# A change to a kernel

A Trainium2 kernel in raw Bass. Each change is traced through the code before it is run; then its result is given, and at the end why.

## The inputs

From the reference program:

~~~python
kernel_name = 'mk_dlrm_tower_d1_rec_r8_f4e223'
~~~

The reference program's inputs, by name, type and shape:

~~~text
r_dense_features: float32 [512, 128]
ids: int32 [512, 26]
tbl_0: float32 [1000, 128]
tbl_1: float32 [1250, 128]
tbl_2: float32 [1000, 128]
tbl_3: float32 [125000, 128]
tbl_4: float32 [1000, 128]
tbl_5: float32 [12500, 128]
tbl_6: float32 [1000, 128]
tbl_7: float32 [1000, 128]
tbl_8: float32 [1000, 128]
tbl_9: float32 [1000, 128]
tbl_10: float32 [1250, 128]
tbl_11: float32 [1000, 128]
tbl_12: float32 [1000, 128]
tbl_13: float32 [1250, 128]
tbl_14: float32 [1000, 128]
tbl_15: float32 [12500, 128]
tbl_16: float32 [12500, 128]
tbl_17: float32 [1250, 128]
tbl_18: float32 [12500, 128]
tbl_19: float32 [1000, 128]
tbl_20: float32 [1250, 128]
tbl_21: float32 [1250, 128]
tbl_22: float32 [1250, 128]
tbl_23: float32 [1250, 128]
tbl_24: float32 [1000, 128]
tbl_25: float32 [12500, 128]
W_top1: float32 [607, 512]
b_top1: float32 [512]
W_top2: float32 [512, 256]
b_top2: float32 [256]
W_top3: float32 [256, 1]
~~~

## The kernel

This version passes the check below.

~~~python
from contextlib import ExitStack
import concourse.bass as bass
from concourse import mybir
F32 = mybir.dt.float32
F32R = mybir.dt.float32r
I16 = mybir.dt.int16
I32 = mybir.dt.int32
U32 = mybir.dt.uint32
ALU = mybir.AluOpType
ACT = mybir.ActivationFunctionType
P = 128
HOT = (0, 2, 4, 6, 7, 8, 9, 11, 12, 14, 19, 24)
FULL, SHORT = 104, 13
APART = 7
def diagonal_at(row, chunk, n):
    if row < FULL:
        return APART * row + 1 + chunk
    i = row - FULL
    return (n + 1) * i + (APART, APART + SHORT * (n + 1), 2 * APART)[chunk]
def cold_fields(F):
    return [f for f in range(F) if f not in HOT]
def dlrm_tower(nc, ids, hot_ids, dense, hot_tables, tables, w1_in, w2_in, vec_in, scratch, out):
    B, F = ids.shape
    D = dense.shape[0]
    N = F + 1
    T = B // P
    COLD = cold_fields(F)
    S = len(HOT)
    C = -(-tables[HOT[0]].shape[0] // P)
    H1, H2 = w1_in.shape[2], w2_in.shape[2]
    O1, O2 = H1 // P, H2 // P
    Q = 4
    G = P // Q
    NQ = N * Q
    R = FULL + SHORT
    assert D == P and T == 4 and N == 27 and H1 == B and O2 == 2
    assert S % 2 == 0 and all(-(-tables[f].shape[0] // P) == C for f in HOT)
    SPLITS = 4
    groups = [COLD[i:i + 4] for i in range(0, len(COLD), 4)]
    NG = len(groups)
    TABLES = 5
    RINGS = 3
    GANGS = 4
    SPAN = G // GANGS
    REPACKS = 4
    PAIRS = S // 2
    WHOLE = PAIRS - 2
    MIDDLE = B // 2
    halved = [(p, h) for h in (0, 1) for p in range(WHOLE, PAIRS)]
    picks = [(2 * p + i, c, None) for p in range(WHOLE) for c in range(C) for i in (0, 1)]
    picks += [(2 * p + i, c, h) for p, h in halved for c in range(C) for i in (0, 1)]
    used_at = {u: n + 1 for n, u in enumerate(picks)}
    in_rounds = [(2 * p, None) for p in range(WHOLE)] + [(2 * p, h) for p, h in halved]
    made = [(s, c, h) for s, h in in_rounds for c in range(C - (1 if s else 2))]
    made_at = {u: n + 1 for n, u in enumerate(made)}
    by_act = [(s, c, h) for s, h in in_rounds for c in range(C - (1 if s else 2), C)]
    act_at = {u: n + 1 for n, u in enumerate(by_act)}
    kept = [(s, None) for s in range(2 * WHOLE)] + [(2 * p + i, h) for p, h in halved for i in (0, 1)]
    kept_at = {u: n + 1 for n, u in enumerate(kept)}
    BEHIND = {(1, 3): 0, (1, 7): 1, (2, 7): 2, (3, 3): 3, (3, 7): 4, (4, 3): 5, (4, 7): 6, (5, 7): 7}
    EARLY = len(BEHIND)
    assert list(BEHIND.values()) == list(range(EARLY)) and EARLY == 2 * NG and PAIRS == 6 and S % SPLITS == 0
    PARTS = [4, 4] + [2] * (S - 2)
    lows = [(s, i) for i in range(4) for s in (0, 1)]
    lows += [(2 * p + s, i) for p in range(1, PAIRS) for i in range(2) for s in (0, 1)]
    low_at = {u: n + 1 for n, u in enumerate(lows)}
    LOW_BEHIND = {0: (0, 0, 2, 2, 3, 4, 5, 5)}
    LOW_BEHIND.update({p: (0, 1, 3, 4) for p in range(1, WHOLE - 1)})
    LOW_BEHIND.update({WHOLE - 1: (0, 1, 3, 4, 5, 6), WHOLE: (1, 2), WHOLE + 1: (2, 3, 4, 5)})
    LEAD = 4
    HALVES = 2
    IN_HALVES = 4
    highs = [(s, i) for p in range(IN_HALVES // 2) for i in range(HALVES) for s in (2 * p, 2 * p + 1)]
    highs += [(s, None) for s in range(IN_HALVES, S)]
    hi_at = {u: n + 1 for n, u in enumerate(highs)}
    WARM = 12
    IDS_FIRST = (2, 4, S)
    AHEAD = 3
    with ExitStack() as ctx:
        def sb(name, shape, dt):
            return ctx.enter_context(nc.sbuf_tensor(name, shape, dt))
        def ps(name, shape, dt):
            return ctx.enter_context(nc.psum_tensor(name, shape, dt))
        def sem(name):
            return ctx.enter_context(nc.semaphore(name))
        ids_i = sb("ids_i", [P, T, F], I32)
        ids_bc = sb("ids_bc", [P, S, B], I16)
        ident = sb("ident", [P, P], F32)
        row_of = sb("row_of", [P, C], F32)
        row_of_i = sb("row_of_i", [P, C], I32)
        dense_t = sb("dense_t", [P, B], F32)
        rows = sb("rows", [P, RINGS, len(COLD), D], F32)
        table = sb("table", [P, TABLES, C, D], F32)
        table_hi = sb("table_hi", [P, SPLITS, C, D], F32R)
        table_lo = sb("table_lo", [P, SPLITS, C, D], F32R)
        one_hot = sb("one_hot", [P, C, 2, B], F32R)
        vecs_t = sb("vecs_t", [P, T, G, N, Q], F32)
        gram_s = sb("gram_s", [P, 2, N, G], F32)
        pairs = sb("pairs", [R, 2, Q, 3 * G], F32)
        w1 = sb("w1", [P, 5, H1], F32)
        w2 = sb("w2", [P, O1, H2], F32)
        vec = sb("vec", [P, O1 + 2 * O2], F32)
        h1 = sb("h1", [P, 2, O1, P], F32)
        square = h1[:].rearrange("p t o b -> p t (o b)")
        h2 = sb("h2", [P, 2, O2, P], F32)
        y = sb("y", [1, P, T], F32)
        first_ids = ids_bc[0:2, 0, :]
        first_ids_f = one_hot[0:2, C - 1, 0, :]
        chosen = one_hot[0:2, C - 1, 1, 0:2 * P].rearrange("k (s p) -> k s p", s=2)
        turned = [ps(f"turned{i}", [P, 4, P], F32) for i in range(2)]
        gram = [ps(f"gram{i}", [P, 4 * P], F32) for i in range(GANGS)]
        acc = [ps(f"acc{i}", [P, B], F32) for i in range(2)]
        ids_landed = sem("ids_landed")
        hot_ids_landed = [sem(f"hot_ids_landed{i}") for i in range(len(IDS_FIRST))]
        table_landed = [sem(f"table_landed{s}") for s in range(S)]
        half_landed = [sem(f"half_landed{s}") for s in range(2)]
        dense_landed = sem("dense_landed")
        w1_landed = sem("w1_landed")
        rest_landed = sem("rest_landed")
        group_landed = [[sem(f"group_landed{t}_{j}") for j in range(NG)] for t in range(T)]
        ident_zero = sem("ident_zero")
        chosen_ready = sem("chosen_ready")
        first_ids_ready = sem("first_ids_ready")
        ids_spread = sem("ids_spread")
        ids_kept_act = sem("ids_kept_act")
        ids_kept_dve = sem("ids_kept_dve")
        ident_ready = sem("ident_ready")
        iota_ready = sem("iota_ready")
        rows_ready = sem("rows_ready")
        tried = sem("tried")
        hi_ready = sem("hi_ready")
        lo_ready = sem("lo_ready")
        hot_dve = sem("hot_dve")
        hot_square = sem("hot_square")
        hot_act = sem("hot_act")
        hot_used = sem("hot_used")
        hot_kept = sem("hot_kept")
        dense_kept = sem("dense_kept")
        group_turned = sem("group_turned")
        group_kept_act = sem("group_kept_act")
        group_kept_dve = sem("group_kept_dve")
        gram_ready = sem("gram_ready")
        moved_act = sem("moved_act")
        moved_dve = sem("moved_dve")
        written = [sem(f"written{t}") for t in range(T)]
        repacked = [sem(f"repacked{t}") for t in range(T)]
        w1_ready = sem("w1_ready")
        acc_ready = sem("acc_ready")
        acc_kept = sem("acc_kept")
        out_written = sem("out_written")
        def one(t):
            return [("one", t, o) for o in range(O1)]
        def rest(t):
            return [("two", t, 0), ("two", t, 1), ("three", t, 0)]
        work = []
        for k in range(0, 2 * GANGS, 2):
            work += [("pick", k // GANGS, 2 * (k % GANGS) + n) for n in range(4)]
            work += [("gram", k // GANGS, k % GANGS), ("gram", k // GANGS, k % GANGS + 1)]
        work += [("turn", 2, 0), ("turn", 2, 1), ("one", 0, 0), ("turn", 2, 2), ("one", 0, 1), ("turn", 2, 3), ("one", 0, 2)]
        work += [("gram", 2, 0), ("one", 0, 3), ("gram", 2, 1), ("two", 0, 0), ("gram", 2, 2), ("two", 0, 1), ("gram", 2, 3)]
        work += [("turn", 3, 0), ("three", 0, 0)] + one(1)
        work += [("turn", 3, 1), ("two", 1, 0), ("turn", 3, 2), ("two", 1, 1), ("turn", 3, 3), ("three", 1, 0)]
        work += [("gram", 3, 0), ("gram", 3, 1), ("one", 2, 0), ("gram", 3, 2), ("gram", 3, 3)] + one(2)[1:]
        work += [("dense", T - 1, o) for o in range(O1)] + rest(2)[:2] + one(3)[:1] + rest(2)[2:] + one(3)[1:] + rest(3)
        layers = [u for u in work if u[0] in ("one", "two", "three")]
        acc_number = {u: n for n, u in enumerate(layers)}
        in_turn = [u for u in layers if u[:2] != ("one", T - 1)]
        follows = {u: in_turn[n - 2] for n, u in enumerate(in_turn) if n >= 2}
        def layer_bank(kind, t, o):
            if (kind, t) == ("one", T - 1):
                return turned[o][:].rearrange("d k b -> d (k b)")[:, 0:P] if o < 2 else gram[o - 2][:, 0:P]
            return acc[in_turn.index((kind, t, o)) % 2][:, 0:P]
        def hot_bank(s, h):
            bank = turned[s % 2][:].rearrange("d k b -> d (k b)") if s // 2 % 2 == 0 else acc[s % 2][:]
            return bank if h is None else bank[:, 0:MIDDLE]
        def hot_columns(s, h):
            return slice(0, B) if h is None else slice(MIDDLE * (s // 2 % 2), MIDDLE * (s // 2 % 2) + MIDDLE)
        def hot_samples(h):
            return slice(0, B) if h is None else slice(MIDDLE * h, MIDDLE * (h + 1))
        def two_of_hots(s, c, h):
            return one_hot[:, c, :, hot_columns(s, h)]
        def one_of_hots(s, c, h):
            return one_hot[:, c, s % 2, hot_columns(s, h)]
        def place_before(s, h):
            if h is None:
                return (s - 2, None)
            return (s - 2 if s // 2 == WHOLE else s - 4, None) if h == 0 else (s, 0)
        def slots(t, first, count):
            return vecs_t[:, t, :, first:first + count, :].rearrange("d g n s -> d n g s")
        def group_bank(t, j):
            n = group_number(t, j)
            return gram[n % 4][:].rearrange("p (k b) -> p k b", k=4) if n < EARLY else turned[n % 2][:]
        def group_number(t, j):
            return NG * t + j
        def gram_bank(g):
            return gram[g % GANGS][:, 0:SPAN * N].rearrange("p (i m) -> p m i", m=N)
        def gram_place(g):
            t, k = divmod(g, GANGS)
            return gram_s[:, t % 2, :, SPAN * k:SPAN * k + SPAN]
        def load_hot_ids(queue, i):
            a, b = (0, *IDS_FIRST)[i:i + 2]
            src = hot_ids[a:b, :].rearrange("(o s) b -> o s b", o=1).to_broadcast([P, b - a, B])
            queue.dma_start(ids_bc[:, a:b, :], src).then_inc(hot_ids_landed[i], 16)
        def write(queue, t, samples):
            queue.wait_ge(moved_act, GANGS // 2 * (t + 1))
            queue.wait_ge(moved_dve, GANGS // 2 * (t + 1))
            for s in samples:
                queue.dma_start(scratch[t, s], gram_s[G * s:G * s + G, t % 2, :, :].rearrange("p m g -> p (m g)")
                                ).then_inc(written[t], 16)
        def every(t, apart, first, count, units):
            flat = scratch[t].rearrange("s n x -> s (n x)")[:, first * G:(first + apart * count) * G]
            return flat.rearrange("s (n x) -> n s x", n=count)[:, :, 0:units * G]
        def repack(queue, t, parts):
            queue.wait_ge(written[t], 16 * Q)
            if t >= 2:
                queue.wait_ge(acc_ready, acc_number["one", t - 2, O1 - 1] + 1)
            for part in parts:
                if part == 0:
                    to = pairs[0:FULL, t % 2, :, :]
                    src = every(t, APART, 1, FULL, 3)
                else:
                    c = part - 1
                    to = pairs[FULL:R, t % 2, :, c * G:c * G + G]
                    src = every(t, N + 1, diagonal_at(FULL, c, N), SHORT, 1)
                queue.dma_start(to, src).then_inc(repacked[t], 16)
        block = ctx.enter_context(nc.Block())
        @block.sync
        def _(sp):
            def load_table(s):
                if s >= TABLES:
                    sp.wait_ge(lo_ready, low_at[s - TABLES, PARTS[s - TABLES] - 1])
                sp.dma_start(table[:, s % TABLES, :, :],
                             hot_tables[:, s * C:(s + 1) * C, :]).then_inc(table_landed[s], 16)
            half = C // HALVES
            for s in (0, 1):
                sp.dma_start(table[:, s, 0:half, :], hot_tables[:, s * C:s * C + half, :]).then_inc(half_landed[s], 16)
            for s in (0, 1):
                sp.dma_start(table[:, s, half:C, :], hot_tables[:, s * C + half:s * C + C, :]).then_inc(table_landed[s], 16)
            for s in range(2, S):
                if s >= AHEAD:
                    sp.wait_ge(table_landed[s - AHEAD], 16)
                load_table(s)
                if s == 2:
                    load_hot_ids(sp, 1)
                if s == 3:
                    load_hot_ids(sp, 2)
                if s == 5:
                    sp.dma_start(dense_t[:], dense).then_inc(dense_landed, 16)
            sp.dma_start(w1[:], w1_in).then_inc(w1_landed, 16)
            sp.dma_start(w2[:], w2_in).then_inc(rest_landed, 16)
            sp.dma_start(vec[:], vec_in).then_inc(rest_landed, 16)
            for t in range(T):
                write(sp, t, (0, 1))
                repack(sp, t, (0, 1) if t == T - 1 else range(REPACKS))
            sp.wait_ge(acc_kept, len(layers))
            sp.dma_start(out.rearrange("(a b) o -> a (b o)", a=1),
                         y[:].rearrange("a p t -> a (p t)")).then_inc(out_written, 16)
            sp.wait_ge(out_written, 16)
        @block.gpsimd
        def _(pool):
            pool.memset(ident[:], 0.0).then_inc(ident_zero, 1)
            pool.iota(row_of_i[:], pattern=[[1, C]], base=0, channel_multiplier=C).then_inc(iota_ready, 1)
            pool.wait_ge(ident_zero, 1)
            pool.affine_select(out=ident[:], in_=ident[:], compare_op=ALU.not_equal, fill=1.0, base=0,
                               pattern=[[-1, P]], channel_multiplier=1).then_inc(ident_ready, 1)
            pool.wait_ge(ids_landed, 16)
            for t in range(T):
                for j, group in enumerate(groups):
                    if t >= RINGS:
                        pool.wait_ge(group_turned, group_number(t - RINGS, j) + 1)
                    for f in group:
                        pool.indirect_dma_start(
                            rows[:, t % RINGS, COLD.index(f), :], None, tables[f],
                            bass.IndirectOffsetOnAxis(ap=ids_i[:, t, f:f + 1].bitcast(U32), axis=0),
                        ).then_inc(group_landed[t][j], 16)
        @block.vector
        def _(dve):
            dve.wait_ge(iota_ready, 1)
            nc.vector.tensor_copy(row_of[:], row_of_i[:]).then_inc(rows_ready, 1)
            dve.wait_ge(rows_ready, 1)
            dve.wait_ge(ident_ready, 1)
            nc.vector.tensor_copy(chosen, ident[0:2, 0:2].rearrange("k (s o) -> k s o", o=1).to_broadcast([2, 2, P])
                                  ).then_inc(chosen_ready, 1)
            dve.wait_ge(hot_ids_landed[0], 16)
            nc.vector.tensor_copy(first_ids_f, first_ids).then_inc(first_ids_ready, 1)
            dve.wait_ge(ids_spread, 2)
            nc.vector.tensor_copy(ids_bc[:, 1, :], acc[1][:]).then_inc(ids_kept_dve, 1)
            def ids_there(s):
                if s == 0:
                    dve.wait_ge(ids_kept_act, 1)
                    dve.wait_ge(ids_kept_dve, 1)
                if s in IDS_FIRST:
                    dve.wait_ge(hot_ids_landed[(0, *IDS_FIRST).index(s)], 16)
            def one_hots_made(p, c, h):
                if p:
                    s, was = place_before(2 * p, h)
                    dve.wait_ge(hot_used, used_at[s + 1, c, was])
                nc.vector.tensor_scalar(two_of_hots(2 * p, c, h), ids_bc[:, 2 * p:2 * p + 2, hot_samples(h)], row_of[:, c:c + 1],
                                        None, ALU.is_equal).then_inc(hot_dve, 1)
            def low_part(s, i):
                if s < IN_HALVES:
                    dve.wait_ge(hi_ready, hi_at[s, i * HALVES // PARTS[s]])
                elif i == 0:
                    dve.wait_ge(hi_ready, hi_at[s, None])
                    if s >= SPLITS:
                        dve.wait_ge(hot_used, used_at[s - SPLITS, C - 1, None])
                cs = slice(i * C // PARTS[s], (i + 1) * C // PARTS[s])
                nc.vector.tensor_tensor(table_lo[:, s % SPLITS, cs, :], table[:, s % TABLES, cs, :],
                                        table_hi[:, s % SPLITS, cs, :], ALU.subtract).then_inc(lo_ready, 1)
            ahead = iter(lows)
            for p, h in [(p, None) for p in range(WHOLE)] + [(p, 0) for p in range(WHOLE, PAIRS)]:
                ids_there(2 * p)
                for c in range(C - 1):
                    if (2 * p, c, h) in made_at:
                        one_hots_made(p, c, h)
                    for _ in range(LOW_BEHIND[p].count(c)):
                        low_part(*next(ahead))
            def step_made(n):
                p, c = WHOLE + n // C, n % C
                if p < PAIRS and c < C - 1:
                    if n >= LEAD:
                        dve.wait_ge(hot_used, used_at[2 * (WHOLE + (n - LEAD) // C) + 1, (n - LEAD) % C, 1])
                    one_hots_made(p, c, 1)
            for n in range(LEAD):
                step_made(n)
            dve.wait_ge(w1_landed, 16)
            nc.vector.tensor_tensor(w1[:, 0, :], w1[:, 0, :], w1[:, 1, :], ALU.add).then_inc(w1_ready, 1)
            def layer_kept(kind, t, o):
                n = acc_number[kind, t, o]
                dve.wait_ge(acc_ready, n + 1)
                if n == 0:
                    dve.wait_ge(rest_landed, 32)
                if kind == "three":
                    last = nc.vector.tensor_copy(y[0:1, :, t].rearrange("a (g s) -> a s g", s=4),
                                                 layer_bank(kind, t, o)[0:1, :].rearrange("a (s g) -> a s g", s=4))
                else:
                    to, bias = (h1, o) if kind == "one" else (h2, O1 + o)
                    last = nc.vector.tensor_scalar(to[:, t % 2, o, :], layer_bank(kind, t, o), vec[:, bias:bias + 1], 0.0,
                                                   ALU.add, ALU.max)
                last.then_inc(acc_kept, 1)
            def group_kept(t, j):
                dve.wait_ge(group_turned, group_number(t, j) + 1)
                nc.vector.tensor_copy(slots(t, 1 + S + 4 * j, len(groups[j])),
                                      group_bank(t, j)[:, 0:len(groups[j]), :].rearrange("d n (g s) -> d n g s", s=Q)).then_inc(group_kept_dve, 1)
            def pairs_moved(t, k):
                g = GANGS * t + k
                dve.wait_ge(gram_ready, g + 1)
                if k == 1 and t >= 2:
                    dve.wait_ge(written[t - 2], 16 * Q)
                nc.vector.tensor_copy(gram_place(g), gram_bank(g)).then_inc(moved_dve, 1)
            for kind, t, i in work:
                if kind == "pick":
                    step_made(C * t + i + LEAD)
                elif kind == "turn":
                    group_kept(t, i)
                elif kind == "gram":
                    if i % 2:
                        pairs_moved(t, i)
                elif kind in ("one", "two", "three"):
                    layer_kept(kind, t, i)
        @block.scalar
        def _(act):
            act.dma_start(first_ids, hot_ids[0:2, :]).then_inc(hot_ids_landed[0], 16)
            act.dma_start(ids_i[:], ids.rearrange("(p t) f -> p t f", t=T)).then_inc(ids_landed, 16)
            act.wait_ge(ident_ready, 1)
            nc.scalar.activation(square[:, 0, 0:1], ident[:, 0:1], ACT.Square).then_inc(tried, 1)
            act.wait_ge(tried, 1)
            act.wait_ge(ids_spread, 1)
            nc.scalar.activation(ids_bc[:, 0, :], acc[0][:], ACT.Copy).then_inc(ids_kept_act, 1)
            def squared(s, h=None, c=C - 1):
                n = act_at[s, c, h]
                if n == 1:
                    act.wait_ge(rows_ready, 1)
                if n == 1:
                    act.wait_ge(ids_kept_act, 1)
                    act.wait_ge(ids_kept_dve, 1)
                if not h and s in IDS_FIRST:
                    act.wait_ge(hot_ids_landed[(0, *IDS_FIRST).index(s)], 16)
                if n > 1:
                    act.wait_ge(hot_act, n - 1)
                nc.scalar.activation(square[:, :, hot_columns(s, h)], ids_bc[:, s:s + 2, hot_samples(h)],
                                     ACT.Square, scale=-1.0, bias=row_of[:, c:c + 1]).then_inc(hot_square, 1)
            def hot_last(s, h=None, c=C - 1):
                act.wait_ge(hot_square, act_at[s, c, h])
                if s:
                    then, was = place_before(s, h)
                    act.wait_ge(hot_used, used_at[then + 1, c, was])
                nc.scalar.activation(two_of_hots(s, c, h), square[:, :, hot_columns(s, h)], ACT.Relu,
                                     scale=-1.0, bias=1.0).then_inc(hot_act, 1)
            def keep_hot(s, h=None):
                act.wait_ge(hot_used, used_at[s, C - 1, h])
                tiles = slice(0, T) if h is None else slice(T // 2 * h, T // 2 * (h + 1))
                nc.scalar.activation(vecs_t[:, tiles, :, 1 + s, :].rearrange("d t g s -> d (t g) s"),
                                     hot_bank(s, h).rearrange("d (x s) -> d x s", s=Q), ACT.Copy).then_inc(hot_kept, 1)
            def groups_kept(p):
                for at in BEHIND:
                    if at[0] == p:
                        group_kept(*divmod(BEHIND[at], NG))
            def group_kept(t, j):
                act.wait_ge(group_turned, group_number(t, j) + 1)
                nc.scalar.activation(slots(t, 1 + S + 4 * j, len(groups[j])),
                                     group_bank(t, j)[:, 0:len(groups[j]), :].rearrange("d n (g s) -> d n g s", s=Q), ACT.Copy).then_inc(group_kept_act, 1)
            def high_part(s):
                act.wait_ge(table_landed[s], 16)
                if s >= SPLITS:
                    act.wait_ge(hot_used, used_at[s - SPLITS, C - 1, None])
                nc.scalar.activation(table_hi[:, s % SPLITS, :, :], table[:, s % TABLES, :, :],
                                     ACT.Copy).then_inc(hi_ready, 1)
            half = C // HALVES
            for s in (0, 1):
                act.wait_ge(half_landed[s], 16)
                nc.scalar.activation(table_hi[:, s, 0:half, :], table[:, s, 0:half, :], ACT.Copy).then_inc(hi_ready, 1)
            for s in (0, 1):
                act.wait_ge(table_landed[s], 16)
                nc.scalar.activation(table_hi[:, s, half:C, :], table[:, s, half:C, :], ACT.Copy).then_inc(hi_ready, 1)
            squared(0, c=C - 2)
            hot_last(0, c=C - 2)
            squared(0)
            hot_last(0)
            for i in range(HALVES):
                for s in (2, 3):
                    act.wait_ge(table_landed[s], 16)
                    nc.scalar.activation(table_hi[:, s, i * half:(i + 1) * half, :], table[:, s, i * half:(i + 1) * half, :],
                                         ACT.Copy).then_inc(hi_ready, 1)
            squared(2)
            keep_hot(0)
            keep_hot(1)
            for p in range(1, WHOLE):
                high_part(2 * p + 2)
                if p > 1:
                    high_part(2 * p + 3)
                hot_last(2 * p)
                if p > 1:
                    keep_hot(2 * p - 2)
                    keep_hot(2 * p - 1)
                if p == 1:
                    high_part(5)
                    act.wait_ge(dense_landed, 16)
                    for t in range(T):
                        last = nc.scalar.activation(vecs_t[:, t, :, 0, :],
                                                    dense_t[:, t * P:t * P + P].rearrange("d (s g) -> d g s", s=Q), ACT.Copy)
                    last.then_inc(dense_kept, 1)
                squared(2 * p + 2, None if p + 1 < WHOLE else 0)
                groups_kept(p)
            hot_last(S - 4, 0)
            high_part(S - 2)
            high_part(S - 1)
            keep_hot(S - 6)
            keep_hot(S - 5)
            squared(S - 2, 0)
            groups_kept(PAIRS - 2)
            hot_last(S - 2, 0)
            keep_hot(S - 4, 0)
            keep_hot(S - 3, 0)
            squared(S - 4, 1)
            hot_last(S - 4, 1)
            squared(S - 2, 1)
            groups_kept(PAIRS - 1)
            keep_hot(S - 2, 0)
            keep_hot(S - 1, 0)
            hot_last(S - 2, 1)
            def pairs_moved(t, k):
                g = GANGS * t + k
                act.wait_ge(gram_ready, g + 1)
                if k == 0 and t >= 2:
                    act.wait_ge(written[t - 2], 16 * Q)
                nc.scalar.activation(gram_place(g), gram_bank(g), ACT.Copy).then_inc(moved_act, 1)
            for kind, t, i in work:
                if kind == "pick" and i == C - 1:
                    keep_hot(2 * (WHOLE + t), 1)
                    keep_hot(2 * (WHOLE + t) + 1, 1)
                if kind == "gram":
                    if i % 2 == 0:
                        pairs_moved(t, i)
                    if i == GANGS - 1:
                        write(act, t, (2, 3))
                        if t == T - 1:
                            repack(act, t, (2, 3))
        @block.tensor
        def _(pe):
            def turn(t, j):
                n = group_number(t, j)
                if 4 <= n < EARLY:
                    pe.wait_ge(group_kept_act, n - 3)
                if n >= EARLY:
                    if n < EARLY + 2:
                        pe.wait_ge(hot_kept, kept_at[S - 1, 1])
                    else:
                        pe.wait_ge(group_kept_dve, n - EARLY - 1)
                pe.wait_ge(group_landed[t][j], 16 * len(groups[j]))
                for i, f in enumerate(groups[j]):
                    last = nc.tensor.transpose(group_bank(t, j)[:, i, :], rows[:, t % RINGS, COLD.index(f), :], ident[:])
                last.then_inc(group_turned, 1)
            def hot(s, c, h):
                if c == 0 and s >= 4:
                    pe.wait_ge(hot_kept, kept_at[(s, 0) if h else (s - 4, None)])
                if s < IN_HALVES and c % (C // HALVES) == 0:
                    pe.wait_ge(hi_ready, hi_at[s, c * HALVES // C])
                elif c == 0 and not h and s >= IN_HALVES:
                    pe.wait_ge(hi_ready, hi_at[s, None])
                first = s // 2 * 2
                if (first, c, h) in act_at:
                    pe.wait_ge(hot_act, act_at[first, c, h])
                else:
                    pe.wait_ge(hot_dve, made_at[first, c, h])
                picked = one_of_hots(s, c, h)
                nc.tensor.matmul(hot_bank(s, h), table_hi[:, s % SPLITS, c, :], picked, start=(c == 0), stop=False)
                pe.wait_ge(lo_ready, low_at[s, c * PARTS[s] // C])
                nc.tensor.matmul(hot_bank(s, h), table_lo[:, s % SPLITS, c, :], picked,
                                 start=False, stop=(c == C - 1)).then_inc(hot_used, 1)
            def gram_products(t, k):
                g = GANGS * t + k
                if k == 0:
                    if t == 0:
                        pe.wait_ge(hot_kept, kept_at[S - 1, 0])
                        pe.wait_ge(dense_kept, 1)
                        pe.wait_ge(group_kept_act, EARLY)
                    if t >= 1:
                        pe.wait_ge(group_kept_dve, NG * (t + 1) - EARLY)
                if t:
                    pe.wait_ge(moved_dve if k % 2 else moved_act, GANGS // 2 * (t - 1) + k // 2 + 1)
                for i in range(SPAN):
                    for s in range(Q):
                        one = vecs_t[:, t, SPAN * k + i, :, s]
                        last = nc.tensor.matmul(gram[k][G * s:G * s + N, i * N:i * N + N], one, one,
                                                start=True, stop=True)
                last.then_inc(gram_ready, 1)
            def dense_part(t, o):
                if (t, o) == (0, 0):
                    pe.wait_ge(w1_ready, 1)
                if t == T - 1 and o >= 2:
                    pe.wait_ge(moved_dve if o % 2 else moved_act, GANGS // 2 * t + 1)
                nc.tensor.matmul(layer_bank("one", t, o), w1[:, 0, o * P:o * P + P], dense_t[:, t * P:t * P + P],
                                 start=True, stop=False)
            def layer(kind, t, o):
                oc = slice(o * P, o * P + P)
                bank = layer_bank(kind, t, o)
                if (kind, t, o) in in_turn[:2]:
                    pe.wait_ge(hot_kept, kept_at[S - 1, 1])
                if (kind, t, o) in follows:
                    pe.wait_ge(acc_kept, acc_number[follows[kind, t, o]] + 1)
                if kind == "one":
                    if t < T - 1:
                        dense_part(t, o)
                    if o == 0:
                        pe.wait_ge(repacked[t], 16 * REPACKS)
                    for c in range(3):
                        last = nc.tensor.matmul(bank, w1[0:R, 2 + c, oc],
                                                pairs[:, t % 2, :, c * G:c * G + G],
                                                start=False, stop=(c == 2))
                elif kind == "two":
                    if (t, o) == (0, 0):
                        pe.wait_ge(rest_landed, 32)
                    for c in range(O1):
                        if o == 0:
                            pe.wait_ge(acc_kept, acc_number["one", t, c] + 1)
                        last = nc.tensor.matmul(bank, w2[:, c, oc], h1[:, t % 2, c, :],
                                                start=(c == 0), stop=(c == O1 - 1))
                else:
                    for c in range(O2):
                        pe.wait_ge(acc_kept, acc_number["two", t, c] + 1)
                        last = nc.tensor.matmul(bank[0:1, :], vec[:, O1 + O2 + c:O1 + O2 + c + 1],
                                                h2[:, t % 2, c, :], start=(c == 0), stop=(c == O2 - 1))
                last.then_inc(acc_ready, 1)
            pe.wait_ge(ident_ready, 1)
            for _ in range(WARM // 3):
                nc.tensor.matmul(gram[0][:, 0:P], ident[:], ident[:], start=True, stop=True)
            pe.wait_ge(chosen_ready, 1)
            pe.wait_ge(first_ids_ready, 1)
            for s in (0, 1):
                nc.tensor.matmul(acc[s][:], chosen[:, s, :], first_ids_f, start=True, stop=True).then_inc(ids_spread, 1)
            for _ in range(WARM // 3):
                nc.tensor.matmul(gram[0][:, 0:P], ident[:], ident[:], start=True, stop=True)
            for s, c, h in picks:
                if h == 1:
                    break
                hot(s, c, h)
                if s % 2 and (s // 2, c) in BEHIND:
                    turn(*divmod(BEHIND[s // 2, c], NG))
            for kind, t, i in work:
                if kind == "pick":
                    hot(2 * (WHOLE + t), i, 1)
                    hot(2 * (WHOLE + t) + 1, i, 1)
                elif kind == "turn":
                    turn(t, i)
                elif kind == "gram":
                    gram_products(t, i)
                elif kind == "dense":
                    dense_part(t, i)
                elif kind in ("one", "two", "three"):
                    layer(kind, t, i)
def kernel(**inputs):
    import numpy as _np
    import concourse.bacc as _bacc
    from concourse import mybir as _mybir
    from concourse.bass_utils import run_bass_kernel_spmd as _run
    given = {name: _np.ascontiguousarray(value) for name, value in inputs.items()}
    ids = given["ids"]
    batch, fields = ids.shape
    n, tiles = fields + 1, batch // P
    dense = given["r_dense_features"]
    width = dense.shape[1]
    cold = cold_fields(fields)
    tables = [given[f"tbl_{f}"] for f in range(fields)]
    hot_ids = ids[:, list(HOT)].reshape(P, tiles, len(HOT)).transpose(2, 1, 0).reshape(len(HOT), batch)
    dense_t = dense.reshape(P // 4, 4, tiles, width).transpose(3, 2, 1, 0).reshape(width, batch)
    hot = []
    for f in HOT:
        rows, wide = tables[f].shape
        chunks = -(-rows // P)
        padded = _np.zeros((P * chunks, wide), tables[f].dtype)
        padded[:rows] = tables[f]
        hot.append(padded.reshape(P, chunks, wide))
    w_top1 = given["W_top1"]
    hidden = w_top1.shape[1]
    field_of = [0] + [f + 1 for f in HOT] + [f + 1 for f in cold]
    pair_at = {pair: i for i, pair in enumerate((i, j) for i in range(n) for j in range(i + 1, n))}
    w1 = _np.zeros((P, 5, hidden), w_top1.dtype)
    w1[:, 0] = w_top1[:width]
    w1[:, 1] = w_top1[-width:]
    for row in range(FULL + SHORT):
        for c in range(3):
            pair = tuple(sorted(field_of[i] for i in divmod(diagonal_at(row, c, n), n)))
            w1[row, 2 + c] = w_top1[width + pair_at[pair]]
    w2 = given["W_top2"].reshape(hidden // P, P, -1).transpose(1, 0, 2)
    vec = _np.concatenate([given[name].reshape(-1, P).T for name in ("b_top1", "b_top2", "W_top3")], axis=1)
    nc = _bacc.Bacc("TRN2", target_bir_lowering=False, num_devices=1)
    arrays, aps = {}, {}
    sent = {"ids": ids, "hot_ids": hot_ids.astype(_np.int16), "dense": dense_t, "hot": _np.concatenate(hot, axis=1),
            "W_top1": w1, "W_top2": w2, "vec": vec}
    sent.update({f"tbl_{f}": tables[f] for f in cold})
    for name, value in sent.items():
        a = _np.ascontiguousarray(value)
        arrays[f"in_{name}"] = a
        aps[name] = nc.dram_tensor(f"in_{name}", a.shape, _mybir.dt.from_np(a.dtype), kind="ExternalInput").ap()
    scratch = nc.dram_tensor("scratch", (tiles, 4, P // 4, n * P // 4), _mybir.dt.float32, kind="Internal").ap()
    out = nc.dram_tensor("out_y", (batch, 1), _mybir.dt.float32, kind="ExternalOutput").ap()
    dlrm_tower(nc, aps["ids"], aps["hot_ids"], aps["dense"], aps["hot"],
               [aps[f"tbl_{f}"] if f in cold else tables[f] for f in range(fields)],
               aps["W_top1"], aps["W_top2"], aps["vec"], scratch, out)
    r = _run(nc, [arrays], core_ids=[0])
    return r.results[0]["out_y"]
~~~

## The check

Each version is built for the chip and then run in the instruction-level simulator with its race detector on. The run must end, and the outputs must be finite and agree with the reference within bounds. A version can fail by a data race, a semaphore race, a deadlock, NaN or inf, wrong values, a read of memory that it has not written, or a refusal by the build. The simulator fills memory that was never written with NaN and refuses most reads of bytes that still belong to an earlier tile.

## Change 1, to the kernel above

~~~diff
--- before.py
+++ after.py
@@ -73,7 +73,7 @@
     highs = [(s, i) for p in range(IN_HALVES // 2) for i in range(HALVES) for s in (2 * p, 2 * p + 1)]
     highs += [(s, None) for s in range(IN_HALVES, S)]
     hi_at = {u: n + 1 for n, u in enumerate(highs)}
-    WARM = 12
+    WARM = (3, 4)
     IDS_FIRST = (2, 4, S)
     AHEAD = 3
     with ExitStack() as ctx:
@@ -103,10 +103,10 @@
         h1 = sb("h1", [P, 2, O1, P], F32)
         square = h1[:].rearrange("p t o b -> p t (o b)")
         h2 = sb("h2", [P, 2, O2, P], F32)
-        y = sb("y", [1, P, T], F32)
+        y = sb("y", [P, T], F32)
         first_ids = ids_bc[0:2, 0, :]
-        first_ids_f = one_hot[0:2, C - 1, 0, :]
-        chosen = one_hot[0:2, C - 1, 1, 0:2 * P].rearrange("k (s p) -> k s p", s=2)
+        first_ids_f = one_hot[:, C - 1, 0, :]
+        chosen = one_hot[:, C - 1, 1, 0:2 * P].rearrange("k (s p) -> k s p", s=2)
         turned = [ps(f"turned{i}", [P, 4, P], F32) for i in range(2)]
         gram = [ps(f"gram{i}", [P, 4 * P], F32) for i in range(GANGS)]
         acc = [ps(f"acc{i}", [P, B], F32) for i in range(2)]
@@ -120,10 +120,10 @@
         group_landed = [[sem(f"group_landed{t}_{j}") for j in range(NG)] for t in range(T)]
         ident_zero = sem("ident_zero")
         chosen_ready = sem("chosen_ready")
+        zeros_ready = sem("zeros_ready")
         first_ids_ready = sem("first_ids_ready")
         ids_spread = sem("ids_spread")
         ids_kept_act = sem("ids_kept_act")
-        ids_kept_dve = sem("ids_kept_dve")
         ident_ready = sem("ident_ready")
         iota_ready = sem("iota_ready")
         rows_ready = sem("rows_ready")
@@ -157,10 +157,10 @@
             work += [("pick", k // GANGS, 2 * (k % GANGS) + n) for n in range(4)]
             work += [("gram", k // GANGS, k % GANGS), ("gram", k // GANGS, k % GANGS + 1)]
         work += [("turn", 2, 0), ("turn", 2, 1), ("one", 0, 0), ("turn", 2, 2), ("one", 0, 1), ("turn", 2, 3), ("one", 0, 2)]
-        work += [("gram", 2, 0), ("one", 0, 3), ("gram", 2, 1), ("two", 0, 0), ("gram", 2, 2), ("two", 0, 1), ("gram", 2, 3)]
+        work += [("one", 0, 3), ("gram", 2, 0), ("gram", 2, 1), ("two", 0, 0), ("two", 0, 1), ("gram", 2, 2), ("gram", 2, 3)]
         work += [("turn", 3, 0), ("three", 0, 0)] + one(1)
-        work += [("turn", 3, 1), ("two", 1, 0), ("turn", 3, 2), ("two", 1, 1), ("turn", 3, 3), ("three", 1, 0)]
-        work += [("gram", 3, 0), ("gram", 3, 1), ("one", 2, 0), ("gram", 3, 2), ("gram", 3, 3)] + one(2)[1:]
+        work += [("turn", 3, 1), ("two", 1, 0), ("turn", 3, 2), ("turn", 3, 3), ("two", 1, 1)]
+        work += [("gram", 3, k) for k in range(GANGS)] + [("three", 1, 0)] + one(2)
         work += [("dense", T - 1, o) for o in range(O1)] + rest(2)[:2] + one(3)[:1] + rest(2)[2:] + one(3)[1:] + rest(3)
         layers = [u for u in work if u[0] in ("one", "two", "three")]
         acc_number = {u: n for n, u in enumerate(layers)}
@@ -253,8 +253,7 @@
                 write(sp, t, (0, 1))
                 repack(sp, t, (0, 1) if t == T - 1 else range(REPACKS))
             sp.wait_ge(acc_kept, len(layers))
-            sp.dma_start(out.rearrange("(a b) o -> a (b o)", a=1),
-                         y[:].rearrange("a p t -> a (p t)")).then_inc(out_written, 16)
+            sp.dma_start(out, y[:]).then_inc(out_written, 16)
             sp.wait_ge(out_written, 16)
         @block.gpsimd
         def _(pool):
@@ -279,16 +278,19 @@
             nc.vector.tensor_copy(row_of[:], row_of_i[:]).then_inc(rows_ready, 1)
             dve.wait_ge(rows_ready, 1)
             dve.wait_ge(ident_ready, 1)
-            nc.vector.tensor_copy(chosen, ident[0:2, 0:2].rearrange("k (s o) -> k s o", o=1).to_broadcast([2, 2, P])
+            nc.vector.memset(first_ids_f.bitcast(F32), 0.0).then_inc(zeros_ready, 1)
+            nc.vector.tensor_copy(chosen, ident[:, 0:2].rearrange("k (s o) -> k s o", o=1).to_broadcast([P, 2, P])
                                   ).then_inc(chosen_ready, 1)
+            dve.wait_ge(zeros_ready, 1)
             dve.wait_ge(hot_ids_landed[0], 16)
-            nc.vector.tensor_copy(first_ids_f, first_ids).then_inc(first_ids_ready, 1)
-            dve.wait_ge(ids_spread, 2)
-            nc.vector.tensor_copy(ids_bc[:, 1, :], acc[1][:]).then_inc(ids_kept_dve, 1)
+            nc.vector.tensor_copy(first_ids_f[0:2, :], first_ids).then_inc(first_ids_ready, 1)
+            for s in (0, 1):
+                dve.wait_ge(ids_spread, s + 1)
+                last = nc.vector.tensor_scalar(one_hot[:, 0, s, :], acc[s][:], row_of[:, 0:1], None, ALU.is_equal)
+            last.then_inc(hot_dve, 1)
             def ids_there(s):
                 if s == 0:
-                    dve.wait_ge(ids_kept_act, 1)
-                    dve.wait_ge(ids_kept_dve, 1)
+                    dve.wait_ge(ids_kept_act, 2)
                 if s in IDS_FIRST:
                     dve.wait_ge(hot_ids_landed[(0, *IDS_FIRST).index(s)], 16)
             def one_hots_made(p, c, h):
@@ -311,7 +313,7 @@
             for p, h in [(p, None) for p in range(WHOLE)] + [(p, 0) for p in range(WHOLE, PAIRS)]:
                 ids_there(2 * p)
                 for c in range(C - 1):
-                    if (2 * p, c, h) in made_at:
+                    if (2 * p, c, h) in made_at and (p or c):
                         one_hots_made(p, c, h)
                     for _ in range(LOW_BEHIND[p].count(c)):
                         low_part(*next(ahead))
@@ -331,8 +333,7 @@
                 if n == 0:
                     dve.wait_ge(rest_landed, 32)
                 if kind == "three":
-                    last = nc.vector.tensor_copy(y[0:1, :, t].rearrange("a (g s) -> a s g", s=4),
-                                                 layer_bank(kind, t, o)[0:1, :].rearrange("a (s g) -> a s g", s=4))
+                    last = nc.vector.tensor_copy(y[:, t:t + 1], layer_bank(kind, t, o)[:, 0:1])
                 else:
                     to, bias = (h1, o) if kind == "one" else (h2, O1 + o)
                     last = nc.vector.tensor_scalar(to[:, t % 2, o, :], layer_bank(kind, t, o), vec[:, bias:bias + 1], 0.0,
@@ -365,15 +366,15 @@
             act.wait_ge(ident_ready, 1)
             nc.scalar.activation(square[:, 0, 0:1], ident[:, 0:1], ACT.Square).then_inc(tried, 1)
             act.wait_ge(tried, 1)
-            act.wait_ge(ids_spread, 1)
-            nc.scalar.activation(ids_bc[:, 0, :], acc[0][:], ACT.Copy).then_inc(ids_kept_act, 1)
+            for s in (0, 1):
+                act.wait_ge(ids_spread, s + 1)
+                nc.scalar.activation(ids_bc[:, s, :], acc[s][:], ACT.Copy).then_inc(ids_kept_act, 1)
             def squared(s, h=None, c=C - 1):
                 n = act_at[s, c, h]
                 if n == 1:
                     act.wait_ge(rows_ready, 1)
                 if n == 1:
-                    act.wait_ge(ids_kept_act, 1)
-                    act.wait_ge(ids_kept_dve, 1)
+                    act.wait_ge(ids_kept_act, 2)
                 if not h and s in IDS_FIRST:
                     act.wait_ge(hot_ids_landed[(0, *IDS_FIRST).index(s)], 16)
                 if n > 1:
@@ -559,17 +560,17 @@
                 else:
                     for c in range(O2):
                         pe.wait_ge(acc_kept, acc_number["two", t, c] + 1)
-                        last = nc.tensor.matmul(bank[0:1, :], vec[:, O1 + O2 + c:O1 + O2 + c + 1],
-                                                h2[:, t % 2, c, :], start=(c == 0), stop=(c == O2 - 1))
+                        last = nc.tensor.matmul(bank[:, 0:1], h2[:, t % 2, c, :], vec[:, O1 + O2 + c:O1 + O2 + c + 1],
+                                                start=(c == 0), stop=(c == O2 - 1))
                 last.then_inc(acc_ready, 1)
             pe.wait_ge(ident_ready, 1)
-            for _ in range(WARM // 3):
+            for _ in range(WARM[0]):
                 nc.tensor.matmul(gram[0][:, 0:P], ident[:], ident[:], start=True, stop=True)
             pe.wait_ge(chosen_ready, 1)
             pe.wait_ge(first_ids_ready, 1)
             for s in (0, 1):
                 nc.tensor.matmul(acc[s][:], chosen[:, s, :], first_ids_f, start=True, stop=True).then_inc(ids_spread, 1)
-            for _ in range(WARM // 3):
+            for _ in range(WARM[1]):
                 nc.tensor.matmul(gram[0][:, 0:P], ident[:], ident[:], start=True, stop=True)
             for s, c, h in picks:
                 if h == 1:
@@ -634,9 +635,9 @@
         arrays[f"in_{name}"] = a
         aps[name] = nc.dram_tensor(f"in_{name}", a.shape, _mybir.dt.from_np(a.dtype), kind="ExternalInput").ap()
     scratch = nc.dram_tensor("scratch", (tiles, 4, P // 4, n * P // 4), _mybir.dt.float32, kind="Internal").ap()
-    out = nc.dram_tensor("out_y", (batch, 1), _mybir.dt.float32, kind="ExternalOutput").ap()
+    out = nc.dram_tensor("out_y", (P, tiles), _mybir.dt.float32, kind="ExternalOutput").ap()
     dlrm_tower(nc, aps["ids"], aps["hot_ids"], aps["dense"], aps["hot"],
                [aps[f"tbl_{f}"] if f in cold else tables[f] for f in range(fields)],
                aps["W_top1"], aps["W_top2"], aps["vec"], scratch, out)
     r = _run(nc, [arrays], core_ids=[0])
-    return r.results[0]["out_y"]
+    return _np.ascontiguousarray(r.results[0]["out_y"].reshape(4, P // 4, tiles).transpose(1, 0, 2)).reshape(batch, 1)
~~~

### Trace

1. The hunks, in order.
- `WARM` becomes `(3, 4)`: warm-up matmuls into `gram[0]`.
- `y` becomes `[P, T]`. `first_ids_f` and `chosen` span 128 partitions of `one_hot[:, C-1]`.
- Semaphores: `zeros_ready` is added, `ids_kept_dve` removed.
- `work` is reordered for tiles 0 to 3; this touches `acc`, `gram`, `h1`, `h2` and `pairs`.
- SP's output DMA is `out, y[:]`.
- DVE: an F32 memset of `first_ids_f`, a wider `chosen`, a copy into two rows, and `one_hot[:, 0, s, :]` made straight from `acc[s]`. `ids_there` waits for `ids_kept_act` 2, and the loop skips (p=0, c=0).
- DVE keeps "three" as a column of `y`.
- ACT copies both `acc[s]` into `ids_bc`; `squared` waits for 2.
- PE: "three" swaps its operands, and the warm loops take the new counts.
- Host: `out_y` is `(P, tiles)` and is transposed at the end.

2. Who writes the 128 rows of the two spread operands? `chosen` is copied from `ident[:, 0:2]` after `ident_ready`, so chosen[k,s,:] = ident[k,s]: row 0 selects s=0, row 1 selects s=1, rows 2..127 are zero. `first_ids_f` is zeroed whole, DVE waits `zeros_ready` 1, then rows 0..1 are written. The columns are disjoint: index 0 for the ids, index 1 for `chosen`. PE waits `chosen_ready` and `first_ids_ready`, and the second follows `zeros_ready`. Every byte is written, no NaN enters, and the sum is the id plus exact zeros.

3. Is the memset legal? Its view is F32 of an F32R tensor, both 4 bytes, in SBUF. Could a build check object that an F32R matmul operand was last written as F32 in rows 2..127? The Trainium skill does not say that the producer must write float32r. The value is zero, so rounding changes nothing. This is left as a risk, not a finding.

4. Spread results. PE increments `ids_spread` once per matmul. At 1, ACT reads `acc[0]` and DVE reads `acc[0]`; at 2, both read `acc[1]`. Data order: only reads meet, and PE writes `acc[1]` meanwhile, a different bank. Is it a bank conflict? The Trainium skill's PSUM page states that ScalarE-read with VectorE-read on one bank and quadrant collides on hardware, reads against reads included. Nothing orders these two reads, and previously ACT took `acc[0]` and DVE `acc[1]`. On silicon this is a real hazard. The check is a simulator with a race detector, and an unordered pair of reads has no writer to change a value. Whether that detector counts two readers of a bank is not shown by any printed line; this is the main uncertainty.

5. When is `acc[0]` next written? `hot_bank(2, None)` is `acc[0]`. PE's `hot(2, 0, None)` waits `hi_ready` hi_at[2,0] = 5, incremented by ACT after both its copies, and `hot_dve` made_at[2,0,None] = 7 (C = 8, six units for s=0), incremented after both DVE reads. The same holds for `acc[1]`. Closed.

6. Count of `hot_dve`. The s=1 `tensor_scalar` carries the one increment, for unit (0,0,None) = 1. The s=0 instruction precedes it on DVE's strict FIFO queue. The loop then skips p=0, c=0 through `and (p or c)`, and c=1 increments to 2 = made_at[0,1,None]. For p=1, c=0 the guard is true and the count is 7. The two low parts behind c=0 still run. The numbering holds.

7. `one_hot[:, 0, s, :]` does not overlap slot 7, which PE reads for the spread. Slot 7 is overwritten by ACT's `hot_last(0)`, which follows `ids_kept_act` 2 and hence `ids_spread` 2. `row_of` is covered by `rows_ready`. The comparison takes one PSUM input and a pointer scalar, with F32R output in SBUF, which is legal for VectorE.

8. `ids_bc`. ACT overwrites `ids_bc[:, 0, :]`, whose rows 0..1 DVE read as `first_ids`; that read precedes `first_ids_ready`, the PE matmul and `ids_spread` 1. Row 1 held the second list only within `ids_bc[0:2, 0]`, and `ids_bc[:, 1]` is not read earlier. DVE at c=1 and ACT in `squared(0, c=C-2)` wait for 2. No remaining line names `ids_kept_dve`.

9. Can the new work order deadlock? PE, DVE and ACT walk the same list, and in its new order no compute step waits for a later item, so only the DMA edges can run backwards. `one(t)` needs `repacked[t]`, hence gram(t) wholly earlier: one(0) follows gram(1), one(1) follows gram(2), and one(2) now follows gram(3). `repack(2)` waits for one(0,3), now before gram(2,0). `repack(3)` waits for one(1,3), before turn(3,1). `pairs_moved(3, 0)` and `(3, 1)` wait `written[1]`, whose SP write follows only `repack(0)`. No cycle.

10. Banks after the reorder. `follows` is recomputed from `in_turn`, so each layer on `acc[n % 2]` waits for the keep of item n-2, numbered by the new `layers`. In the middle, three(1,0) waits for two(1,0), and one(2,0) waits for two(1,1). For tile 3, dense o=2,3 wait `moved_act`/`moved_dve` 7, which is gram 12 and 13. `turned` is free because gram(3,0) waited `group_kept_dve` 8. turn(3,0) is group 12 and waits 3, so group 10 in its bank is kept.

11. `h1` and `h2`. DVE writes h1[0] for one(2,0) after PE has passed two(0,*) in order. two(3,*) writes h2[1] after three(1,0), which is later than before but still ahead of rest(3). `pairs` slot 1 is read by one(1) and refilled by repack(3) after `acc_ready` of one(1,3). Closed.

12. "three" swapped: stationary `h2[:, t%2, c, :]` is [128,128], moving is a [128,1] column of `vec`, output `bank[:, 0:1]` is [128,1]. Start on c=0, stop on c=1; both operands F32. DVE copies the same column to `y[:, t:t+1]`, all 128 partitions written. SP waits `acc_kept` len(layers) before `out, y[:]`, both [128,4].

13. Sample order. Old: `y[0, 4g+s, t]` = column 32s+g. New: y partition 32s+g, and the host's `reshape(4, 32, 4).transpose(1, 0, 2)` yields [g,s,t], flat (4g+s)*4+t. Identical.

14. Warm matmuls write `gram[0]`, next written by turn(0,0) on the same engine. Harmless.

15. Weighing. No data, semaphore, deadlock or value fault follows from the code. The riskiest new access is the paired read of `acc[s]`; its later overwrite is closed by PE's `hi_ready` and `hot_dve` waits, while the collision of two readers stays a hardware hazard that a race detector may or may not count. Second is the F32 memset under an F32R operand. The forecast is a pass.

Verdict before the run: it passes the check (chance of passing: 70 in 100).

### Result

The version failed with a data race.

~~~text
PsumBankConflict: PSUM bank conflict (core 0): Activation READ(acc0) and the earlier DVE READ(acc0) both use PSUM bank 6, partitions 0-31, and nothing orders them: the earlier instruction is DVE instruction #5 and engine Activation is only synchronized with DVE instructions through #4.
Prior Instruction I-320 : DVE TensorScalarPtr wait:S[ids_spread]>=1 out=[dt.float32r@one_hot_set:[[8192, 128], [1, 512]]] in=[dt.float32@acc0_set:[[512, 128], [1, 512]], dt.float32@row_of_set:[[8, 128], [1, 1]]] op0=AluOpType.is_equal reverse0=False op1=AluOpType.bypass reverse1=False apply_transpose=False is_tensor_scalar_addr=False is_scalar_tensor_tensor=False is_tensor_tensor_scan=False negate_second_output=False 
Current Instruction I-596 : ACT Activation wait:S[ids_spread]>=1 out=[dt.int16@ids_bc_set:[[6144, 128], [1, 512]]] in=[dt.float32@acc0_set:[[512, 128], [1, 512]], 0, 1, 0] func=ActivationFunctionType.Copy  update:S[ids_kept_act]++1
~~~

## Trying a fix

Step 4 found it: the unordered reads of `acc[0]`, DVE's I-320 and Activation's I-596, are the message's bank 6 pair. `ids_spread` 1 releases both. `acc[1]` has the same slip at 2. A repair must order ACT's copy after DVE's read on each bank.

~~~diff
--- before.py
+++ after.py
@@ -122,4 +122,5 @@
         chosen_ready = sem("chosen_ready")
         zeros_ready = sem("zeros_ready")
+        first_read = sem("first_read")
         first_ids_ready = sem("first_ids_ready")
         ids_spread = sem("ids_spread")
@@ -287,6 +288,6 @@
             for s in (0, 1):
                 dve.wait_ge(ids_spread, s + 1)
-                last = nc.vector.tensor_scalar(one_hot[:, 0, s, :], acc[s][:], row_of[:, 0:1], None, ALU.is_equal)
-            last.then_inc(hot_dve, 1)
+                nc.vector.tensor_scalar(one_hot[:, 0, s, :], acc[s][:], row_of[:, 0:1], None, ALU.is_equal
+                                        ).then_inc((first_read, hot_dve)[s], 1)
             def ids_there(s):
                 if s == 0:
@@ -369,4 +370,5 @@
             for s in (0, 1):
                 act.wait_ge(ids_spread, s + 1)
+                act.wait_ge((first_read, hot_dve)[s], 1)
                 nc.scalar.activation(ids_bc[:, s, :], acc[s][:], ACT.Copy).then_inc(ids_kept_act, 1)
             def squared(s, h=None, c=C - 1):
~~~

ACT now copies `acc[0]` after `first_read` 1 and `acc[1]` after `hot_dve` 1, so each DVE read is complete first. `hot_dve` keeps its numbering, and DVE's next increment follows `ids_kept_act` 2, hence ACT's wait. DVE needs nothing from ACT before these reads, so no cycle appears. One semaphore is added. A later fault in the reordered work or the swapped "three" could still be hidden, but the counts recomputed from the lists make a pass likely. Chance of passing: 88 in 100.

The patched version passed the check.

The run confirms that ordering ACT's copy after DVE's read on each bank satisfies the check; it was not run on a chip. The patch cures the fault and keeps the direct one-hots. It gives up the overlap of the two reads of one bank; ACT's copy of `acc[0]` may still overlap DVE's read of `acc[1]`. "A repair must order ACT's copy after DVE's read" is too strong: the opposite order would serve too. "DVE needs nothing from ACT before these reads" is not exact: DVE waits for `hot_ids_landed[0]`, and ACT issues that DMA. ACT issues it ahead of its own waits, so still no cycle appears.

## Why change 1 failed

The deciding rule is in the Trainium skill's PSUM page: two engines may not be on one bank and quadrant at once, reads against reads included. A shared wait on the producing matmul orders neither reader against the other.

Before the change each bank had one reader here, ACT on `acc[0]` and DVE on `acc[1]`.

A chip would be harmed whenever the reads overlap: that page measured this pairing as `PSUM_COLLISION`, status 1004, with mostly wrong data read. This kernel on a chip: not run.

The trace in hindsight. Step 4 said "Nothing orders these two reads" and cited the rule that reads collide too. It then leaned on the argument that two reads have "no writer to change a value" and left open whether the detector counts two readers. Step 15's "No data, semaphore, deadlock or value fault follows from the code" is false: the unordered pair that step 4 had found is the fault reported, and step 15 kept it only as a hardware hazard.

The check's text does not name PSUM bank conflicts, but the result shows that it counts one as a data race.

Step 5 is right that the later overwrite is ordered, with counts 5 and 7, but it orders a writer after both readers and not the readers with each other. The memset of step 3 remains in the patched version, which passed, so the check does not object to it.

To carry over. When a change lets a second engine read a PSUM bank that another engine already reads, look for waits that order the two reads, directly or through another engine; a shared wait on the producing matmul orders neither against the other, and unordered reads of one bank and quadrant conflict.
